# A change to a kernel

A Trainium2 kernel in raw Bass. Each change is traced through the code before it is run; then its result is given, and at the end why.

## The inputs

From the reference program:

~~~python
kernel_name = 'mk_seq_postln_d1_jaxref_r8_f10af3'
~~~

The reference program's inputs, by name, type and shape:

~~~text
L0_attn_x: float32 [4, 512, 128]
L0_attn_W_qkv: float32 [384, 128]
L0_attn_W_out: float32 [128, 128]
L0_ffn_gate_w: float32 [64, 128]
L0_ffn_gate_bias: float32 [64]
L0_ffn_Wg: float32 [64, 88, 128]
L0_ffn_Wu: float32 [64, 88, 128]
L0_ffn_Wd: float32 [64, 128, 88]
L0_ffn_Sg: float32 [176, 128]
L0_ffn_Su: float32 [176, 128]
L0_ffn_Sd: float32 [128, 176]
~~~

## The kernel

This version passes the check below. Parts that the changes do not touch are left out, as marked.

~~~python
from contextlib import ExitStack
import concourse.bass as bass
from concourse import mybir
TOK, E = 2048, 128
BATCH, SEQ = 4, 512
HEADS, HD = 16, 8
P = 128
NT = TOK // P
TPB = SEQ // P
NE, INTER = 64, 88
SHARED = 2 * INTER
GROUPS, TOPK, TOPG = 8, 8, 4
GE = NE // GROUPS
RSCALE = 2.5
SC = -(-SHARED // P)
RC = NE * INTER // P
NCH = SC + RC
QB = TOK // 512
HA = HD + 1
GH = 4
CW = 4 * P
C_CAUSAL = 0
C_HMASK = C_CAUSAL + P
C_BMASK = C_HMASK + GH
C_TRI = C_BMASK + HEADS * HA
C_IDENT = C_TRI + GROUPS * GROUPS
C_END = C_IDENT + P
def build(nc, x_tok, x_t, w_qkv, w_out, gate_w, gate_bias, w_chunks, consts, out):
    f32 = mybir.dt.float32
    f32r = mybir.dt.float32r
    ALU = mybir.AluOpType
    ACT = mybir.ActivationFunctionType
    AX = mybir.AxisListType
    ds = bass.ds
    ctx = ExitStack()
    with ctx:
        def sb(name, shape, dt=f32):
            return ctx.enter_context(nc.sbuf_tensor(name, shape, dt))
        def sem(name):
            return ctx.enter_context(nc.semaphore(name))
        xtok = sb("xtok", [P, NT, E])
        xt = sb("xt", [P, 4, P])
        wqkv = sb("wqkv", [P, 3 * E])
        wo = sb("wo", [P, E])
        gw = sb("gw", [P, NE])
        bias = sb("bias", [P, NE])
        cst = sb("cst", [P, C_END])
        causal = cst[:, C_CAUSAL:C_CAUSAL + P]
        hmask = cst[:, C_HMASK:C_HMASK + GH]
        bmask = cst[:, C_BMASK:C_BMASK + HEADS * HA]
        tri = cst[:, C_TRI:C_TRI + GROUPS * GROUPS]
        ident = cst[:, C_IDENT:C_IDENT + P]
        neg = sb("neg", [P, 4, 3 * P])
        fea = sb("fea", [P, 4, 3 * P])
        vaug = sb("vaug", [P, 4, HEADS, HA])
        qm = sb("qm", [P, 4, GH, P])
        am = sb("am", [P, 2, HEADS, P])
        sm = sb("sm", [P, 4, HEADS * HA])
        den = sb("den", [P, 2, HEADS])
        rden = sb("rden", [P, 2, HEADS])
        ao = sb("ao", [P, 2, E])
        aot = sb("aot", [P, 2, E])
        xa = sb("xa", [P, TPB, E])
# ... lines 64 to 102 left out
        mv2 = sb("mv2", [P, NT, 2])
        vare2 = sb("vare2", [P, NT])
        std2 = sb("std2", [P, NT])
        rstd2 = sb("rstd2", [P, NT])
        yo = xtok
        bank = [ctx.enter_context(nc.psum_tensor(f"bank{i}", [P, 512], f32)) for i in range(8)]
        pj, ob, sbk, tbk = bank[0], bank[1], bank[2], bank[3]
        att = bank[4:8]
        ou = bank[0:4]
        gbk = [bank[4], bank[7]]
        ubk, rbk = bank[5], bank[6]
        s_cst = sem("s_cst")
        s_xtok = sem("s_xtok")
        s_xt = [sem(f"s_xt{i}") for i in range(4)]
        s_ones = sem("s_ones")
        s_proj = sem("s_proj")
        s_min = sem("s_min")
        s_exp = sem("s_exp")
        s_elu = sem("s_elu")
        s_vev = sem("s_vev")
        s_qm = sem("s_qm")
        s_att = sem("s_att")
        s_mask = sem("s_mask")
        s_o = sem("s_o")
        s_st = sem("s_st")
        s_sm = sem("s_sm")
        s_den = sem("s_den")
        s_rden = sem("s_rden")
        s_ao = sem("s_ao")
        s_aot = sem("s_aot")
        s_aote = sem("s_aote")
        s_y = sem("s_y")
        s_xa = sem("s_xa")
# ... lines 136 to 164 left out
        s_d = sem("s_d")
# ... lines 166 to 177 left out
        def _(sp):
            def load_x(t, b, c):
                sp.dma_start(xt[:, c, :], x_t[:, ds(t * P, P)]).then_inc(s_xt[c], 16)
            for c in range(4):
                load_x(c, 0, c)
                if c == 0:
                    sp.dma_start(wqkv[:, :], w_qkv).then_inc(s_cst, 16)
                    sp.dma_start(cst[:, :], consts).then_inc(s_cst, 16)
            sp.dma_start(wo[:, :], w_out).then_inc(s_cst, 16)
            sp.dma_start(gw[:, :], gate_w).then_inc(s_cst, 16)
            sp.dma_start(bias[:, :], gate_bias).then_inc(s_cst, 16)
            sp.dma_start(xtok[:, :, :], x_tok).then_inc(s_xtok, 16)
            for ci in range(2):
                sp.dma_start(raw[:, ci, :], w_chunks[ci]).then_inc(s_raw[ci], 16)
            with sp.Fori(1, BATCH) as b:
                for c in range(4):
                    sp.wait_ge(s_proj, 4 * b + c - 3)
                    load_x(4 * b + c, b, c)
            with sp.Fori(1, NCH // 2) as i:
                for k in range(2):
                    sp.wait_ge(s_wh, 2 * i + k - 1)
                    sp.wait_ge(s_wl, 2 * i + k - 1)
                    sp.dma_start(raw[:, k, :], w_chunks[ds(2 * i + k, 1)].rearrange("a p n -> p (a n)"))\
                      .then_inc(s_raw[k], 16)
            for n in range(QB):
                sp.wait_ge(s_yo, 4 * (n + 1))
                sp.dma_start(out[:, 4 * n:4 * n + 4, :], yo[:, 4 * n:4 * n + 4, :]).then_inc(s_out, 16)
            sp.wait_ge(s_out, 16 * QB)
        @block.gpsimd
        def _(pool):
            for c in range(4):
                pool.memset(vaug[:, c, :, HD:HA], 1.0).then_inc(s_ones, 1)
            pool.sem_inc(s_x1l, 1)
            pool.wait_ge(s_cst, 80)
            def by_head(t, c):
                pool.wait_ge(s_elu, t + 1)
                nc.gpsimd.tensor_tensor(qm[:, c], fea[:, c, 0:P].unsqueeze(1).to_broadcast([P, GH, P]),
                                        hmask.unsqueeze(2).to_broadcast([P, GH, P]), ALU.mult)\
                    .then_inc(s_qm, 1)
            def finish(b):
                pool.wait_ge(s_x1, 4 * b + 4)
                nc.gpsimd.tensor_copy(x1[:, ds(4 * b, 4), :], x1s[:, :, :]).then_inc(s_x1c, 1)
                pool.wait_ge(s_x1te, b + 1)
                pool.wait_ge(s_x1h, b + 1)
                nc.gpsimd.tensor_tensor(x1tl[:, ds(512 * b, 512)], x1ts[:, :],
                                        x1th[:, ds(512 * b, 512)].bitcast(f32), ALU.subtract)\
                    .then_inc(s_x1l, 1)
            def batch(b, first, last):
                for c in range(4):
                    if not (last and c >= 2):
                        by_head(4 * b + c + 2, (c + 2) % 4)
                    if c == 1 and not first:
                        finish(b - 1)
            by_head(0, 0)
            by_head(1, 1)
            batch(0, True, False)
            with pool.Fori(1, BATCH - 1) as b:
                batch(b, False, False)
            batch(BATCH - 1, False, True)
            finish(BATCH - 1)
            def split_weights(ci, k, i):
                pool.wait_ge(s_wh, ci + 1)
                nc.gpsimd.tensor_tensor(wl[:, k, :], raw[:, k, 0:3 * P], wh[:, k, 0:3 * P].bitcast(f32),
                                        ALU.subtract).then_inc(s_wl, 1)
            def chunk(ci, k, last):
                for n in range(QB):
                    pool.wait_ge(s_hhi, 4 * ci + n + 1)
                    nc.gpsimd.tensor_tensor(hlo[:, n, :], hh[:, n, :], hhi[:, n, :].bitcast(f32),
                                            ALU.subtract).then_inc(s_hlo, 1)
                    if n == 2 and not last:
                        split_weights(ci + 1, 1 - k, 0)
            split_weights(0, 0, 0)
            for ci in range(SC):
                chunk(ci, ci % 2, False)
            with pool.Fori(1, NCH // 2 - 1) as i:
                for k in range(2):
                    chunk(2 * i + k, k, False)
            chunk(NCH - 2, 0, False)
            chunk(NCH - 1, 1, True)
        @block.scalar
        def _(act):
            act.wait_ge(s_ones, 4)
            def exps(t, c):
                act.wait_ge(s_min, t + 1)
                nc.scalar.activation(neg[:, c, :], neg[:, c, :], ACT.Exp).then_inc(s_exp, 1)
                act.wait_ge(s_elu, t + 1)
                nc.scalar.activation(vaug[:, c, :, 0:HD],
                                     pj[:, 3 * P:4 * P].rearrange("p (h d) -> p h d", h=HEADS), ACT.Copy)\
                    .then_inc(s_vev, 1)
            def out_transpose(t, k):
                act.wait_ge(s_aot, t + 1)
                nc.scalar.activation(aot[:, k, :], tbk[:, 0:P], ACT.Copy).then_inc(s_aote, 1)
            def deviation(b):
                act.wait_ge(s_vare, b + 1)
                nc.scalar.activation(std[:, :], vare[:, :], ACT.Sqrt).then_inc(s_std, 1)
            def finish(b):
                act.wait_ge(s_x1t, b + 1)
                act.wait_ge(s_x1l, b + 1)
                nc.scalar.activation(x1ts[:, :], tbk[:, :], ACT.Copy).then_inc(s_x1te, 1)
                nc.scalar.activation(x1th[:, ds(512 * b, 512)], tbk[:, :], ACT.Copy).then_inc(s_x1h, 1)
                act.wait_ge(s_lg, b + 1)
                nc.scalar.activation(lg[:, ds(4 * b, 4), :],
                                     tbk[:, 0:4 * NE].rearrange("p (c e) -> p c e", c=4), ACT.Copy)\
                    .then_inc(s_lge, 1)
            def batch(b, first, last):
                for c in range(4):
                    t = 4 * b + c
                    if not (last and c >= 2):
                        exps(t + 2, (c + 2) % 4)
                    if not (first and c == 0):
                        out_transpose(t - 1, (c + 1) % 2)
                    if c == 0 and not first:
                        deviation(b - 1)
                    if c == 1 and not first:
                        finish(b - 1)
            exps(0, 0)
            exps(1, 1)
            batch(0, True, False)
            with act.Fori(1, BATCH - 1) as b:
                batch(b, False, False)
            batch(BATCH - 1, False, True)
            out_transpose(NT - 1, 1)
            deviation(BATCH - 1)
            finish(BATCH - 1)
            act.wait_ge(s_lge, BATCH)
            nc.scalar.activation(sc[:, :, :], lg[:, :, :], ACT.Sigmoid).then_inc(s_sig, 1)
            def split_weights(ci, k, loaded):
                act.wait_ge(s_raw[k], loaded)
                nc.scalar.activation(wh[:, k, :], raw[:, k, :], ACT.Copy).then_inc(s_wh, 1)
            def upper(u, n):
                act.wait_ge(s_h, u + 1)
                nc.scalar.activation(hhi[:, n, :], hh[:, n, :], ACT.Copy).then_inc(s_hhi, 1)
            def chunk(ci, k, i, first, last):
                for n in range(QB):
                    u = 4 * ci + n
                    act.wait_ge(s_g, u + 1)
                    nc.scalar.activation(sg[:, n, :], gbk[n % 2][:, :], ACT.Silu).then_inc(s_silu, 1)
                    if not (first and n == 0):
                        upper(u - 1, (n + 3) % 4)
                    if n == 2 and not last:
                        if not first:
                            act.wait_ge(s_d, 4 * ci)
                        split_weights(ci + 1, 1 - k, 16 * (i + 1) if k == 0 else 16 * (i + 2))
            split_weights(0, 0, 16)
            chunk(0, 0, 0, True, False)
            chunk(1, 1, 0, False, False)
            for n in range(QB):
                act.wait_ge(s_rtt, n + 1)
                nc.scalar.activation(rt[:, 512 * n:512 * n + 512], rbk[:, :], ACT.Copy).then_inc(s_rte, 1)
            with act.Fori(1, NCH // 2 - 1) as i:
                for k in range(2):
                    chunk(2 * i + k, k, i, False, False)
# ... lines 330 to 332 left out
            for n in range(QB):
                act.wait_ge(s_d, 4 * NCH - 3 + n)
                nc.scalar.activation(osb[:, n, :], ou[n][:, :], ACT.Copy).then_inc(s_osb, 1)
            for n in range(QB):
                act.wait_ge(s_va2, n + 1)
                nc.scalar.activation(std2[:, 4 * n:4 * n + 4], vare2[:, 4 * n:4 * n + 4], ACT.Sqrt)\
                    .then_inc(s_sd2, 1)
        @block.vector
        def _(dve):
            V = nc.vector
            dve.wait_ge(s_cst, 80)
            def elu(t, c):
                dve.wait_ge(s_proj, t + 1)
                V.tensor_scalar(neg[:, c, :], pj[:, 0:3 * P], 0.0, None, ALU.min).then_inc(s_min, 1)
                dve.wait_ge(s_exp, t + 1)
                V.scalar_tensor_tensor(fea[:, c, :], pj[:, 0:3 * P], 0.0, neg[:, c, :], ALU.max, ALU.add)\
                    .then_inc(s_elu, 1)
            def mask(t, k):
                for g in range(4):
                    dve.wait_ge(s_att, 4 * t + g + 1)
                    V.tensor_tensor(am[:, k, GH * g:GH * g + GH, :],
                                    att[g][:, :].rearrange("p (h l) -> p h l", h=GH),
                                    causal.unsqueeze(1).to_broadcast([P, GH, P]), ALU.mult)\
                        .then_inc(s_mask, 1)
            def state(b, c):
                dve.wait_ge(s_st, 3 * b + c + 1)
                V.tensor_tensor(sm[:, c, :], sbk[:, 0:HEADS * HA], bmask, ALU.mult).then_inc(s_sm, 1)
            def divide(t, k):
                dve.wait_ge(s_o, t + 1)
                o = ob[:, 0:HEADS * HA].rearrange("p (h a) -> p h a", h=HEADS)
                V.tensor_scalar(den[:, k, :].unsqueeze(2), o[:, :, HD:HA], 1e-6, None, ALU.max).then_inc(s_den, 1)
                dve.wait_ge(s_den, t + 1)
                V.reciprocal(rden[:, k, :], den[:, k, :]).then_inc(s_rden, 1)
                dve.wait_ge(s_rden, t + 1)
                V.tensor_tensor(ao[:, k, :].rearrange("p (h d) -> p h d", h=HEADS), o[:, :, 0:HD],
                                rden[:, k, :].unsqueeze(2).to_broadcast([P, HEADS, HD]), ALU.mult)\
                    .then_inc(s_ao, 1)
            def residual(t, c):
                dve.wait_ge(s_y, t + 1)
                V.tensor_tensor(xa[:, c, :], tbk[:, P:2 * P], xtok[:, ds(t, 1), :].rearrange("p a e -> p (a e)"),
                                ALU.add).then_inc(s_xa, 1)
                dve.wait_ge(s_xa, t + 1)
                V.bn_stats(bns[:, c, :], xa[:, c, :]).then_inc(s_bn, 1)
            def finish_a(b):
                half = E // 2
                dve.wait_ge(s_bn, 4 * b + 4)
                V.tensor_tensor(st[:, :, 0:1], bns[:, :, 1:2], bns[:, :, 4:5], ALU.add).then_inc(s_mv, 1)
                V.tensor_tensor(st[:, :, 1:2], bns[:, :, 1:2], bns[:, :, 4:5], ALU.subtract).then_inc(s_mv, 1)
                V.tensor_tensor(st[:, :, 2:3], bns[:, :, 2:3], bns[:, :, 5:6], ALU.add).then_inc(s_mv, 1)
                dve.wait_ge(s_mv, 6 * b + 3)
                V.tensor_scalar(mean[:, :].unsqueeze(2), st[:, :, 0:1], 0.5, None, ALU.mult).then_inc(s_mv, 1)
                V.tensor_tensor(st[:, :, 3:4], st[:, :, 1:2], st[:, :, 1:2], ALU.mult).then_inc(s_mv, 1)
                V.tensor_scalar(st[:, :, 4:5], st[:, :, 2:3], 0.5 / half, 1e-5, ALU.mult, ALU.add).then_inc(s_mv, 1)
                dve.wait_ge(s_mv, 6 * b + 6)
                V.scalar_tensor_tensor(vare[:, :].unsqueeze(2), st[:, :, 3:4], 0.25, st[:, :, 4:5],
                                       ALU.mult, ALU.add).then_inc(s_vare, 1)
            def finish_b(b):
                dve.wait_ge(s_std, b + 1)
                V.reciprocal(rstd[:, :], std[:, :]).then_inc(s_rstd, 1)
                dve.wait_ge(s_rstd, b + 1)
                dve.wait_ge(s_x1l, b + 1)
                for c in range(4):
                    V.tensor_scalar(x1s[:, c, :], xa[:, c, :], mean[:, c:c + 1], rstd[:, c:c + 1],
                                    ALU.subtract, ALU.mult).then_inc(s_x1, 1)
            def batch(b, first, last):
                for c in range(4):
                    t = 4 * b + c
                    if not (last and c >= 2):
                        elu(t + 2, (c + 2) % 4)
                    if not (last and c == 3):
                        mask(t + 1, (c + 1) % 2)
                    if c == 0 and not first:
                        residual(t - 1, 3)
                        finish_a(b - 1)
                        finish_b(b - 1)
                    elif c:
                        residual(t - 1, c - 1)
                    divide(t, c % 2)
                    if c < 3:
                        state(b, c)
            elu(0, 0)
            elu(1, 1)
            dve.wait_ge(s_xtok, 16)
            mask(0, 0)
            batch(0, True, False)
            with dve.Fori(1, BATCH - 1) as b:
                batch(b, False, False)
            batch(BATCH - 1, False, True)
            residual(NT - 1, 3)
            finish_a(BATCH - 1)
            finish_b(BATCH - 1)
            steps = [0]
            def step(ins):
                steps[0] += 1
                ins.then_inc(s_rch, 1)
            def after():
                dve.wait_ge(s_rch, steps[0])
            def shared_unit(u):
                n = u % 4
                dve.wait_ge(s_silu, u + 1)
                dve.wait_ge(s_u, u + 1)
                V.tensor_tensor(hh[:, n, :], ubk[:, :], sg[:, n, :], ALU.mult).then_inc(s_h, 1)
            dve.wait_ge(s_sig, 1)
            sview = sfc[:, :, :].rearrange("p (t g) e -> p t (g e)", t=NT)
# ... lines 437 to 509 left out
            V.tensor_tensor(rw2[:, :, 1, :], sc[:, :, :], rw2[:, :, 0, :], ALU.subtract).then_inc(s_rw, 1)
            def chunk(ci):
                for n in range(QB):
                    u = 4 * ci + n
                    r = u - 4 * SC
                    dve.wait_ge(s_silu, u + 1)
                    dve.wait_ge(s_u, u + 1)
                    V.tensor_tensor(ug[:, n, :], ubk[:, :], sg[:, n, :], ALU.mult).then_inc(s_ug, 1)
                    dve.wait_ge(s_ug, r + 1)
                    dve.wait_ge(s_r, r + 1)
                    V.tensor_tensor(hh[:, n, :], rbk[:, :], ug[:, n, :], ALU.mult).then_inc(s_h, 1)
            with dve.Fori(1, NCH // 2) as i:
                for k in range(2):
                    chunk(2 * i + k)
            for n in range(QB):
                dve.wait_ge(s_ot, n + 1)
                q = slice(4 * n, 4 * n + 4)
                V.tensor_tensor(z[:, q, :], bank[4 + n][:, :].rearrange("p (c e) -> p c e", c=4), x1[:, q, :],
                                ALU.add).then_inc(s_z, 1)
                dve.wait_ge(s_z, n + 1)
                for t in range(4 * n, 4 * n + 4):
# ... lines 531 to 534 left out
                dve.wait_ge(s_mv2, 4 * n + 4)
                V.tensor_scalar(vare2[:, q].unsqueeze(2), mv2[:, q, 1:2], 1e-5, None, ALU.add).then_inc(s_va2, 1)
            for n in range(QB):
                q = slice(4 * n, 4 * n + 4)
# ... lines 539 to 541 left out
                for t in range(4 * n, 4 * n + 4):
                    V.tensor_scalar(yo[:, t, :], z[:, t, :], mv2[:, t, 0:1], rstd2[:, t:t + 1],
                                    ALU.subtract, ALU.mult).then_inc(s_yo, 1)
        @block.tensor
        def _(pe):
            mm = nc.tensor.matmul
            def project(t, c, nth, first):
                pe.wait_ge(s_xt[c], 16 * nth)
                if not first:
                    pe.wait_ge(s_elu, t)
                    pe.wait_ge(s_vev, t)
                mm(pj[:, 0:P], wqkv[:, 0:E], xt[:, c, :], start=True, stop=True)
                mm(pj[:, P:2 * P], wqkv[:, E:2 * E], xt[:, c, :], start=True, stop=True)
                mm(pj[:, 2 * P:4 * P], xt[:, c, :], wqkv[:, E:3 * E], start=True, stop=True).then_inc(s_proj, 1)
            def scores(t, c, first):
                pe.wait_ge(s_qm, t + 1)
                pe.wait_ge(s_elu, t + 1)
                for g in range(4):
                    if not first:
                        pe.wait_ge(s_mask, 4 * t + g - 3)
                    rows = slice(32 * g, 32 * g + 32)
                    mm(att[g][:, :], fea[rows, c, P:2 * P], qm[rows, c].rearrange("p h l -> p (h l)"),
                       start=True, stop=True).then_inc(s_att, 1)
            def sums(b, c, first):
                t = 4 * b + c
                pe.wait_ge(s_mask, 4 * t + 4)
                pe.wait_ge(s_vev, t + 1)
                if not first:
                    pe.wait_ge(s_ao, t)
                if c:
                    pe.wait_ge(s_sm, 3 * b + c)
                    mm(ob[:, 0:HEADS * HA], fea[:, c, 0:P], sm[:, c - 1, :], start=True, stop=False,
                       skip_group_check=True)
                for h in range(HEADS):
                    last = mm(ob[:, HA * h:HA * h + HA], am[:, c % 2, h, :], vaug[:, c, h, :],
                              start=(c == 0 and h == 0), stop=(h == HEADS - 1), skip_group_check=True)
                last.then_inc(s_o, 1)
                if c < 3:
                    if c == 0 and not first:
                        pe.wait_ge(s_sm, 3 * b)
                    elif c:
                        pe.wait_ge(s_sm, 3 * b + c)
                    mm(sbk[:, 0:HEADS * HA], fea[:, c, 2 * P:3 * P],
                       vaug[:, c].rearrange("p h a -> p (h a)"), start=(c == 0), stop=True,
                       skip_group_check=True).then_inc(s_st, 1)
            def output(t, k, first):
                pe.wait_ge(s_ao, t + 1)
                if not first:
                    pe.wait_ge(s_xa, t)
                nc.tensor.transpose(tbk[:, 0:P], ao[:, k, :], ident).then_inc(s_aot, 1)
                pe.wait_ge(s_aote, t + 1)
                mm(tbk[:, P:2 * P], aot[:, k, :], wo[:, :], start=True, stop=True).then_inc(s_y, 1)
            def finish(b):
                pe.wait_ge(s_x1, 4 * b + 4)
                for c in range(4):
                    last = nc.tensor.transpose(tbk[:, P * c:P * c + P], x1s[:, c, :], ident)
                last.then_inc(s_x1t, 1)
                pe.wait_ge(s_x1te, b + 1)
                pe.wait_ge(s_x1h, b + 1)
                for c in range(4):
                    last = mm(tbk[:, NE * c:NE * c + NE], x1ts[:, P * c:P * c + P], gw[:, :], start=True, stop=True)
                last.then_inc(s_lg, 1)
            def batch(b, first, last):
                for c in range(4):
                    t = 4 * b + c
                    if not (last and c >= 2):
                        project(t + 2, (c + 2) % 4, b + 1 + (c >= 2), False)
                    if not (last and c == 3):
                        scores(t + 1, (c + 1) % 4, False)
                    if c == 2 and not first:
                        pe.wait_ge(s_lge, b)
                    if not (first and c == 0):
                        output(t - 1, (c + 1) % 2, first and c == 1)
                    if c == 1 and not first:
                        pe.wait_ge(s_xa, t)
                        finish(b - 1)
                    sums(b, c, first and c == 0)
            pe.wait_ge(s_cst, 80)
            project(0, 0, 1, True)
            project(1, 1, 1, False)
            scores(0, 0, True)
            batch(0, True, False)
            with pe.Fori(1, BATCH - 1) as b:
                batch(b, False, False)
            batch(BATCH - 1, False, True)
            output(NT - 1, 1, False)
            finish(BATCH - 1)
            def product(dst, k, col, hi, lo, start, stop):
                mm(dst, wh[:, k, col:col + P], hi, start=start, stop=False, skip_group_check=True)
                mm(dst, wh[:, k, col:col + P], lo, start=False, stop=False, skip_group_check=True)
                return mm(dst, wl[:, k, col:col + P], hi, start=False, stop=stop, skip_group_check=True)
            def down(u, k, n, start):
                pe.wait_ge(s_hlo, u + 1)
                product(ou[n][:, :], k, 2 * P, hhi[:, n, :], hlo[:, n, :], start, True).then_inc(s_d, 1)
            def chunk(ci, k, routed, first_ever=False, first_routed=False, start_banks=False):
                pe.wait_ge(s_wh, ci + 1)
                pe.wait_ge(s_wl, ci + 1)
                for n in range(QB):
                    u = 4 * ci + n
                    r = u - 4 * SC
                    xs = slice(512 * n, 512 * n + 512)
                    if not (first_ever and n < 2):
                        pe.wait_ge(s_silu, u - 1)
                    product(gbk[n % 2][:, :], k, 0, x1th[:, xs], x1tl[:, xs], True, True).then_inc(s_g, 1)
                    if not routed or (first_routed and n == 0):
                        if not (first_ever and n == 0):
                            pe.wait_ge(s_h, u)
                    else:
                        pe.wait_ge(s_ug, r)
                    product(ubk[:, :], k, P, x1th[:, xs], x1tl[:, xs], True, True).then_inc(s_u, 1)
                    if routed:
                        pe.wait_ge(s_h, u)
                        mm(rbk[:, :], wh[:, k, 3 * P:4 * P], rt[:, xs], start=True, stop=True).then_inc(s_r, 1)
                    if not (first_ever and n < 2):
                        down(u - 2, k if n >= 2 else 1 - k, (n + 2) % 4,
                             first_ever or (start_banks and n < 2))
# ... lines 658 to 662 left out
            for n in range(QB):
                if n:
                    pe.wait_ge(s_rte, n)
                for c in range(4):
                    last = nc.tensor.transpose(rbk[:, P * c:P * c + P],
                                               rw2[:, 4 * n + c].rearrange("p a e -> p (a e)"), ident)
                last.then_inc(s_rtt, 1)
            pe.wait_ge(s_rte, QB)
            chunk(2, 0, True, first_routed=True)
# ... lines 672 to 677 left out
            for n in range(QB):
# ... lines 679 to 681 left out
                for c in range(4):
                    last = nc.tensor.transpose(bank[4 + n][:, P * c:P * c + P], osb[:, n, P * c:P * c + P], ident)
                last.then_inc(s_ot, 1)
def layouts(L0_attn_x, L0_attn_W_qkv, L0_attn_W_out, L0_ffn_gate_w, L0_ffn_gate_bias, L0_ffn_Wg, L0_ffn_Wu,
            L0_ffn_Wd, L0_ffn_Sg, L0_ffn_Su, L0_ffn_Sd):
    import numpy as np
    x = np.asarray(L0_attn_x).reshape(TOK, E)
    chunks = np.zeros((NCH, P, CW), np.float32)
    def rows_to_columns(w, first, count, at):
        full = np.zeros((count * P, E), np.float32)
        full[:w.shape[0]] = w
        chunks[first:first + count, :, at:at + P] = full.reshape(count, P, E).transpose(0, 2, 1)
# ... lines 694 to 699 left out
    chunks[0:SC, :, 2 * P:3 * P] = sd.reshape(SC, P, E)
    chunks[SC:, :, 2 * P:3 * P] = np.asarray(L0_ffn_Wd).transpose(0, 2, 1).reshape(RC, P, E)
    expert = np.arange(NE * INTER) // INTER
    pick = (np.arange(P)[:, None] % NE == expert[None, :]).astype(np.float32)
    chunks[SC:, :, 3 * P:4 * P] = pick.reshape(P, RC, P).transpose(1, 0, 2)
    cst = np.zeros((P, C_END), np.float32)
    p = np.arange(P)
    scale = float(HD) ** -0.5
    cst[:, C_CAUSAL:C_CAUSAL + P] = p[:, None] <= p[None, :]
    cst[:, C_HMASK:C_HMASK + GH] = (p[:, None] // HD % GH == np.arange(GH)[None, :]) * scale
    cst[:, C_BMASK:C_BMASK + HEADS * HA] = (p[:, None] // HD == np.arange(HEADS * HA)[None, :] // HA) * scale
    g = np.arange(GROUPS)
    cst[:, C_TRI:C_TRI + GROUPS * GROUPS] = (g[None, :] < g[:, None]).reshape(1, -1)
    cst[:, C_IDENT:C_IDENT + P] = p[:, None] == p[None, :]
    return {
        "x_tok": np.ascontiguousarray(x.reshape(NT, P, E).transpose(1, 0, 2)),
        "x_t": np.ascontiguousarray(x.T),
        "w_qkv": np.ascontiguousarray(np.asarray(L0_attn_W_qkv).T),
        "w_out": np.ascontiguousarray(np.asarray(L0_attn_W_out).T),
# ... lines 719 to 723 left out
def kernel(**inputs):
    import concourse.bacc as _bacc
    from concourse.bass_utils import run_bass_kernel_spmd as _run
    nc = _bacc.Bacc("TRN2", target_bir_lowering=False, num_devices=1)
    arrays, args = {}, []
    for name, a in layouts(**inputs).items():
        arrays[f"in_{name}"] = a
        args.append(nc.dram_tensor(f"in_{name}", a.shape, mybir.dt.from_np(a.dtype), kind="ExternalInput").ap())
    o = nc.dram_tensor("out_x", (BATCH, SEQ, E), mybir.dt.float32, kind="ExternalOutput").ap()
    build(nc, *args, o.rearrange("b (j p) e -> p (b j) e", p=P))
    r = _run(nc, [arrays], core_ids=[0])
    return r.results[0]["out_x"]
~~~

## The check

Each version is built for the chip and then run in the instruction-level simulator with its race detector on. The run must end, and the outputs must be finite and agree with the reference within bounds. A version can fail by a data race, a semaphore race, a deadlock, NaN or inf, wrong values, a read of memory that it has not written, or a refusal by the build. The simulator fills memory that was never written with NaN and refuses most reads of bytes that still belong to an earlier tile. The race detector takes semaphore waits and drains, with what follows from them, as order. Queue order serves between TensorE's matmuls and transposes, except in the row-tile case below; on another engine it does not order a compute instruction's write after an earlier compute instruction's read, whatever the distance. It also counts as data races, when nothing orders them, two engines on one PSUM bank and 32-partition quadrant, reads included; two matmuls from different row tiles of one tiling mode into one bank and quadrant; and two Pool instructions in which different Q7 cores both read or both write the same 16 partitions, the cores being counted from each operand's start partition. A wait on an engine's compute instruction covers its earlier compute instructions. Most reads of SBUF or PSUM bytes last written under another tensor's name are refused, padding included.

## Change 1, to the kernel above

~~~diff
--- before.py
+++ after.py
@@ -17,11 +17,11 @@
 NCH = SC + RC
 QB = TOK // 512
 HA = HD + 1
-GH = 4
+HP = HA * HD
+THIRDS = ((0, 6), (6, 5), (11, 5))
 CW = 4 * P
 C_CAUSAL = 0
-C_HMASK = C_CAUSAL + P
-C_BMASK = C_HMASK + GH
+C_BMASK = C_CAUSAL + P
 C_TRI = C_BMASK + HEADS * HA
 C_IDENT = C_TRI + GROUPS * GROUPS
 C_END = C_IDENT + P
@@ -46,15 +46,19 @@
         bias = sb("bias", [P, NE])
         cst = sb("cst", [P, C_END])
         causal = cst[:, C_CAUSAL:C_CAUSAL + P]
-        hmask = cst[:, C_HMASK:C_HMASK + GH]
         bmask = cst[:, C_BMASK:C_BMASK + HEADS * HA]
         tri = cst[:, C_TRI:C_TRI + GROUPS * GROUPS]
         ident = cst[:, C_IDENT:C_IDENT + P]
-        neg = sb("neg", [P, 4, 3 * P])
-        fea = sb("fea", [P, 4, 3 * P])
+        ex = sb("ex", [P, 4, 2 * E])
+        re = sb("re", [P, 4, 2 * E])
+        fea = sb("fea", [P, 4, 2 * E])
         vaug = sb("vaug", [P, 4, HEADS, HA])
-        qm = sb("qm", [P, 4, GH, P])
-        am = sb("am", [P, 2, HEADS, P])
+        pr = sb("pr", [P, 2, HEADS, HA, HD])
+        qs = sb("qs", [P, 2, HEADS, HA, HD])
+        hs = sb("hs", [P, 2, HEADS * HA, HD // 2])
+        qt = sb("qt", [P, 2, P])
+        num = sb("num", [P, 2, HEADS, HA])
+        nsum = sb("nsum", [P, 2, HEADS, HA])
         sm = sb("sm", [P, 4, HEADS * HA])
         den = sb("den", [P, 2, HEADS])
         rden = sb("rden", [P, 2, HEADS])
@@ -106,8 +110,8 @@
         rstd2 = sb("rstd2", [P, NT])
         yo = xtok
         bank = [ctx.enter_context(nc.psum_tensor(f"bank{i}", [P, 512], f32)) for i in range(8)]
-        pj, ob, sbk, tbk = bank[0], bank[1], bank[2], bank[3]
-        att = bank[4:8]
+        pj, sbk, ob, tbk = bank[0], bank[1], bank[2], bank[3]
+        cum = bank[4:7]
         ou = bank[0:4]
         gbk = [bank[4], bank[7]]
         ubk, rbk = bank[5], bank[6]
@@ -116,13 +120,18 @@
         s_xt = [sem(f"s_xt{i}") for i in range(4)]
         s_ones = sem("s_ones")
         s_proj = sem("s_proj")
-        s_min = sem("s_min")
-        s_exp = sem("s_exp")
-        s_elu = sem("s_elu")
+        s_ex = sem("s_ex")
+        s_re = sem("s_re")
+        s_fea = sem("s_fea")
         s_vev = sem("s_vev")
-        s_qm = sem("s_qm")
-        s_att = sem("s_att")
-        s_mask = sem("s_mask")
+        s_pr = sem("s_pr")
+        s_cum = sem("s_cum")
+        s_qs = sem("s_qs")
+        s_hs = sem("s_hs")
+        s_num = sem("s_num")
+        s_nsum = sem("s_nsum")
+        s_qt = sem("s_qt")
+        s_qte = sem("s_qte")
         s_o = sem("s_o")
         s_st = sem("s_st")
         s_sm = sem("s_sm")
@@ -208,12 +217,18 @@
             for c in range(4):
                 pool.memset(vaug[:, c, :, HD:HA], 1.0).then_inc(s_ones, 1)
             pool.sem_inc(s_x1l, 1)
-            pool.wait_ge(s_cst, 80)
-            def by_head(t, c):
-                pool.wait_ge(s_elu, t + 1)
-                nc.gpsimd.tensor_tensor(qm[:, c], fea[:, c, 0:P].unsqueeze(1).to_broadcast([P, GH, P]),
-                                        hmask.unsqueeze(2).to_broadcast([P, GH, P]), ALU.mult)\
-                    .then_inc(s_qm, 1)
+            def outer(t, c, k):
+                pool.wait_ge(s_fea, t + 1)
+                pool.wait_ge(s_vev, t + 1)
+                nc.gpsimd.tensor_tensor(
+                    pr[:, k], fea[:, c, E:2 * E].rearrange("p (h d) -> p h d", h=HEADS).unsqueeze(2)
+                    .to_broadcast([P, HEADS, HA, HD]),
+                    vaug[:, c].unsqueeze(3).to_broadcast([P, HEADS, HA, HD]), ALU.mult).then_inc(s_pr, 1)
+            def pairs(t, k):
+                pool.wait_ge(s_qs, 3 * t + 3)
+                v = qs[:, k].rearrange("p h a d -> p (h a) d")
+                nc.gpsimd.tensor_tensor(hs[:, k], v[:, :, 0:HD // 2], v[:, :, HD // 2:HD], ALU.add)\
+                    .then_inc(s_hs, 1)
             def finish(b):
                 pool.wait_ge(s_x1, 4 * b + 4)
                 nc.gpsimd.tensor_copy(x1[:, ds(4 * b, 4), :], x1s[:, :, :]).then_inc(s_x1c, 1)
@@ -224,12 +239,16 @@
                     .then_inc(s_x1l, 1)
             def batch(b, first, last):
                 for c in range(4):
+                    t = 4 * b + c
                     if not (last and c >= 2):
-                        by_head(4 * b + c + 2, (c + 2) % 4)
+                        outer(t + 2, (c + 2) % 4, c % 2)
+                    if not (last and c == 3):
+                        pairs(t + 1, (c + 1) % 2)
                     if c == 1 and not first:
                         finish(b - 1)
-            by_head(0, 0)
-            by_head(1, 1)
+            outer(0, 0, 0)
+            outer(1, 1, 1)
+            pairs(0, 0)
             batch(0, True, False)
             with pool.Fori(1, BATCH - 1) as b:
                 batch(b, False, False)
@@ -244,7 +263,7 @@
                     pool.wait_ge(s_hhi, 4 * ci + n + 1)
                     nc.gpsimd.tensor_tensor(hlo[:, n, :], hh[:, n, :], hhi[:, n, :].bitcast(f32),
                                             ALU.subtract).then_inc(s_hlo, 1)
-                    if n == 2 and not last:
+                    if n == 1 and not last:
                         split_weights(ci + 1, 1 - k, 0)
             split_weights(0, 0, 0)
             for ci in range(SC):
@@ -258,12 +277,15 @@
         def _(act):
             act.wait_ge(s_ones, 4)
             def exps(t, c):
-                act.wait_ge(s_min, t + 1)
-                nc.scalar.activation(neg[:, c, :], neg[:, c, :], ACT.Exp).then_inc(s_exp, 1)
-                act.wait_ge(s_elu, t + 1)
+                act.wait_ge(s_proj, t + 1)
+                nc.scalar.activation(ex[:, c, :], pj[:, 0:2 * E], ACT.Exp).then_inc(s_ex, 1)
+                nc.scalar.activation(re[:, c, :], pj[:, 0:2 * E], ACT.Relu).then_inc(s_re, 1)
                 nc.scalar.activation(vaug[:, c, :, 0:HD],
-                                     pj[:, 3 * P:4 * P].rearrange("p (h d) -> p h d", h=HEADS), ACT.Copy)\
+                                     pj[:, 2 * E:3 * E].rearrange("p (h d) -> p h d", h=HEADS), ACT.Copy)\
                     .then_inc(s_vev, 1)
+            def query(t, k):
+                act.wait_ge(s_qt, t + 1)
+                nc.scalar.activation(qt[:, k, :], tbk[:, 2 * P:3 * P], ACT.Copy).then_inc(s_qte, 1)
             def out_transpose(t, k):
                 act.wait_ge(s_aot, t + 1)
                 nc.scalar.activation(aot[:, k, :], tbk[:, 0:P], ACT.Copy).then_inc(s_aote, 1)
@@ -284,6 +306,8 @@
                     t = 4 * b + c
                     if not (last and c >= 2):
                         exps(t + 2, (c + 2) % 4)
+                    if not (last and c == 3):
+                        query(t + 1, (c + 1) % 2)
                     if not (first and c == 0):
                         out_transpose(t - 1, (c + 1) % 2)
                     if c == 0 and not first:
@@ -292,6 +316,7 @@
                         finish(b - 1)
             exps(0, 0)
             exps(1, 1)
+            query(0, 0)
             batch(0, True, False)
             with act.Fori(1, BATCH - 1) as b:
                 batch(b, False, False)
@@ -310,14 +335,14 @@
             def chunk(ci, k, i, first, last):
                 for n in range(QB):
                     u = 4 * ci + n
+                    if n == 2 and not last:
+                        if not first:
+                            act.wait_ge(s_d, 4 * ci)
+                        split_weights(ci + 1, 1 - k, 16 * (i + 1) if k == 0 else 16 * (i + 2))
                     act.wait_ge(s_g, u + 1)
                     nc.scalar.activation(sg[:, n, :], gbk[n % 2][:, :], ACT.Silu).then_inc(s_silu, 1)
                     if not (first and n == 0):
                         upper(u - 1, (n + 3) % 4)
-                    if n == 2 and not last:
-                        if not first:
-                            act.wait_ge(s_d, 4 * ci)
-                        split_weights(ci + 1, 1 - k, 16 * (i + 1) if k == 0 else 16 * (i + 2))
             split_weights(0, 0, 16)
             chunk(0, 0, 0, True, False)
             chunk(1, 1, 0, False, False)
@@ -342,24 +367,31 @@
             V = nc.vector
             dve.wait_ge(s_cst, 80)
             def elu(t, c):
-                dve.wait_ge(s_proj, t + 1)
-                V.tensor_scalar(neg[:, c, :], pj[:, 0:3 * P], 0.0, None, ALU.min).then_inc(s_min, 1)
-                dve.wait_ge(s_exp, t + 1)
-                V.scalar_tensor_tensor(fea[:, c, :], pj[:, 0:3 * P], 0.0, neg[:, c, :], ALU.max, ALU.add)\
-                    .then_inc(s_elu, 1)
-            def mask(t, k):
-                for g in range(4):
-                    dve.wait_ge(s_att, 4 * t + g + 1)
-                    V.tensor_tensor(am[:, k, GH * g:GH * g + GH, :],
-                                    att[g][:, :].rearrange("p (h l) -> p h l", h=GH),
-                                    causal.unsqueeze(1).to_broadcast([P, GH, P]), ALU.mult)\
-                        .then_inc(s_mask, 1)
+                dve.wait_ge(s_re, t + 1)
+                V.scalar_tensor_tensor(fea[:, c, :], ex[:, c, :], 1.0, re[:, c, :], ALU.min, ALU.add)\
+                    .then_inc(s_fea, 1)
+            def times_q(t, c, k):
+                for j, (h0, m) in enumerate(THIRDS):
+                    dve.wait_ge(s_cum, 3 * t + j + 1)
+                    V.tensor_tensor(qs[:, k, h0:h0 + m],
+                                    cum[j][:, 0:HP * m].rearrange("p (h a d) -> p h a d", h=m, a=HA),
+                                    fea[:, c, HD * h0:HD * (h0 + m)].rearrange("p (h d) -> p h d", h=m)
+                                    .unsqueeze(2).to_broadcast([P, m, HA, HD]), ALU.mult).then_inc(s_qs, 1)
             def state(b, c):
                 dve.wait_ge(s_st, 3 * b + c + 1)
                 V.tensor_tensor(sm[:, c, :], sbk[:, 0:HEADS * HA], bmask, ALU.mult).then_inc(s_sm, 1)
-            def divide(t, k):
-                dve.wait_ge(s_o, t + 1)
-                o = ob[:, 0:HEADS * HA].rearrange("p (h a) -> p h a", h=HEADS)
+            def divide(t, b, c, k):
+                dve.wait_ge(s_hs, t + 1)
+                V.tensor_reduce(num[:, k].rearrange("p h a -> p (h a)"), hs[:, k], AX.X, ALU.add)\
+                    .then_inc(s_num, 1)
+                dve.wait_ge(s_num, t + 1)
+                o = num[:, k]
+                if c:
+                    dve.wait_ge(s_o, 3 * b + c)
+                    V.tensor_tensor(nsum[:, k], ob[:, 0:HEADS * HA].rearrange("p (h a) -> p h a", h=HEADS),
+                                    num[:, k], ALU.add).then_inc(s_nsum, 1)
+                    dve.wait_ge(s_nsum, 3 * b + c)
+                    o = nsum[:, k]
                 V.tensor_scalar(den[:, k, :].unsqueeze(2), o[:, :, HD:HA], 1e-6, None, ALU.max).then_inc(s_den, 1)
                 dve.wait_ge(s_den, t + 1)
                 V.reciprocal(rden[:, k, :], den[:, k, :]).then_inc(s_rden, 1)
@@ -397,23 +429,23 @@
             def batch(b, first, last):
                 for c in range(4):
                     t = 4 * b + c
+                    divide(t, b, c, c % 2)
                     if not (last and c >= 2):
                         elu(t + 2, (c + 2) % 4)
                     if not (last and c == 3):
-                        mask(t + 1, (c + 1) % 2)
+                        times_q(t + 1, (c + 1) % 4, (c + 1) % 2)
+                    if c < 3:
+                        state(b, c)
                     if c == 0 and not first:
                         residual(t - 1, 3)
                         finish_a(b - 1)
                         finish_b(b - 1)
                     elif c:
                         residual(t - 1, c - 1)
-                    divide(t, c % 2)
-                    if c < 3:
-                        state(b, c)
             elu(0, 0)
             elu(1, 1)
+            times_q(0, 0, 0)
             dve.wait_ge(s_xtok, 16)
-            mask(0, 0)
             batch(0, True, False)
             with dve.Fori(1, BATCH - 1) as b:
                 batch(b, False, False)
@@ -548,46 +580,41 @@
             def project(t, c, nth, first):
                 pe.wait_ge(s_xt[c], 16 * nth)
                 if not first:
-                    pe.wait_ge(s_elu, t)
                     pe.wait_ge(s_vev, t)
-                mm(pj[:, 0:P], wqkv[:, 0:E], xt[:, c, :], start=True, stop=True)
-                mm(pj[:, P:2 * P], wqkv[:, E:2 * E], xt[:, c, :], start=True, stop=True)
-                mm(pj[:, 2 * P:4 * P], xt[:, c, :], wqkv[:, E:3 * E], start=True, stop=True).then_inc(s_proj, 1)
-            def scores(t, c, first):
-                pe.wait_ge(s_qm, t + 1)
-                pe.wait_ge(s_elu, t + 1)
-                for g in range(4):
+                mm(pj[:, 0:3 * E], xt[:, c, :], wqkv[:, :], start=True, stop=True).then_inc(s_proj, 1)
+            def running(t, k, first):
+                pe.wait_ge(s_pr, t + 1)
+                for j, (h0, m) in enumerate(THIRDS):
                     if not first:
-                        pe.wait_ge(s_mask, 4 * t + g - 3)
-                    rows = slice(32 * g, 32 * g + 32)
-                    mm(att[g][:, :], fea[rows, c, P:2 * P], qm[rows, c].rearrange("p h l -> p (h l)"),
-                       start=True, stop=True).then_inc(s_att, 1)
+                        pe.wait_ge(s_qs, 3 * t + j - 2)
+                    mm(cum[j][:, 0:HP * m], causal, pr[:, k, h0:h0 + m].rearrange("p h a d -> p (h a d)"),
+                       start=True, stop=True).then_inc(s_cum, 1)
+            def query(t, c, read):
+                pe.wait_ge(s_fea, t + 1)
+                if read is not None:
+                    pe.wait_ge(s_xa, read)
+                nc.tensor.transpose(tbk[:, 2 * P:3 * P], fea[:, c, 0:E], ident).then_inc(s_qt, 1)
             def sums(b, c, first):
                 t = 4 * b + c
-                pe.wait_ge(s_mask, 4 * t + 4)
-                pe.wait_ge(s_vev, t + 1)
-                if not first:
-                    pe.wait_ge(s_ao, t)
                 if c:
+                    pe.wait_ge(s_qte, t + 1)
                     pe.wait_ge(s_sm, 3 * b + c)
-                    mm(ob[:, 0:HEADS * HA], fea[:, c, 0:P], sm[:, c - 1, :], start=True, stop=False,
-                       skip_group_check=True)
-                for h in range(HEADS):
-                    last = mm(ob[:, HA * h:HA * h + HA], am[:, c % 2, h, :], vaug[:, c, h, :],
-                              start=(c == 0 and h == 0), stop=(h == HEADS - 1), skip_group_check=True)
-                last.then_inc(s_o, 1)
+                    if not (first and c == 1):
+                        pe.wait_ge(s_nsum, 3 * b + c - 1)
+                    mm(ob[:, 0:HEADS * HA], qt[:, c % 2, :], sm[:, c - 1, :], start=True, stop=True)\
+                        .then_inc(s_o, 1)
                 if c < 3:
                     if c == 0 and not first:
                         pe.wait_ge(s_sm, 3 * b)
-                    elif c:
-                        pe.wait_ge(s_sm, 3 * b + c)
-                    mm(sbk[:, 0:HEADS * HA], fea[:, c, 2 * P:3 * P],
+                    elif c == 0:
+                        pe.wait_ge(s_vev, t + 1)
+                        pe.wait_ge(s_fea, t + 1)
+                    mm(sbk[:, 0:HEADS * HA], fea[:, c, E:2 * E],
                        vaug[:, c].rearrange("p h a -> p (h a)"), start=(c == 0), stop=True,
                        skip_group_check=True).then_inc(s_st, 1)
-            def output(t, k, first):
+            def output(t, k, later):
                 pe.wait_ge(s_ao, t + 1)
-                if not first:
-                    pe.wait_ge(s_xa, t)
+                pe.wait_ge(s_qte, later)
                 nc.tensor.transpose(tbk[:, 0:P], ao[:, k, :], ident).then_inc(s_aot, 1)
                 pe.wait_ge(s_aote, t + 1)
                 mm(tbk[:, P:2 * P], aot[:, k, :], wo[:, :], start=True, stop=True).then_inc(s_y, 1)
@@ -606,25 +633,27 @@
                     t = 4 * b + c
                     if not (last and c >= 2):
                         project(t + 2, (c + 2) % 4, b + 1 + (c >= 2), False)
-                    if not (last and c == 3):
-                        scores(t + 1, (c + 1) % 4, False)
+                    sums(b, c, first)
                     if c == 2 and not first:
                         pe.wait_ge(s_lge, b)
+                    if not (last and c == 3):
+                        query(t + 1, (c + 1) % 4, None if first and c < 2 else t - 1)
+                        running(t + 1, (c + 1) % 2, False)
                     if not (first and c == 0):
-                        output(t - 1, (c + 1) % 2, first and c == 1)
+                        output(t - 1, (c + 1) % 2, NT if last and c == 3 else t + 2)
                     if c == 1 and not first:
                         pe.wait_ge(s_xa, t)
                         finish(b - 1)
-                    sums(b, c, first and c == 0)
             pe.wait_ge(s_cst, 80)
             project(0, 0, 1, True)
             project(1, 1, 1, False)
-            scores(0, 0, True)
+            query(0, 0, None)
+            running(0, 0, True)
             batch(0, True, False)
             with pe.Fori(1, BATCH - 1) as b:
                 batch(b, False, False)
             batch(BATCH - 1, False, True)
-            output(NT - 1, 1, False)
+            output(NT - 1, 1, NT)
             finish(BATCH - 1)
             def product(dst, k, col, hi, lo, start, stop):
                 mm(dst, wh[:, k, col:col + P], hi, start=start, stop=False, skip_group_check=True)
@@ -705,8 +734,7 @@
     cst = np.zeros((P, C_END), np.float32)
     p = np.arange(P)
     scale = float(HD) ** -0.5
-    cst[:, C_CAUSAL:C_CAUSAL + P] = p[:, None] <= p[None, :]
-    cst[:, C_HMASK:C_HMASK + GH] = (p[:, None] // HD % GH == np.arange(GH)[None, :]) * scale
+    cst[:, C_CAUSAL:C_CAUSAL + P] = (p[:, None] <= p[None, :]) * scale
     cst[:, C_BMASK:C_BMASK + HEADS * HA] = (p[:, None] // HD == np.arange(HEADS * HA)[None, :] // HA) * scale
     g = np.arange(GROUPS)
     cst[:, C_TRI:C_TRI + GROUPS * GROUPS] = (g[None, :] < g[:, None]).reshape(1, -1)
~~~

### Trace

1. Hunks in order.
 - Constants: `GH` and `hmask` go; `HP`=72 and `THIRDS` arrive.
 - Buffers: `neg`, `qm`, `am` go; `ex`, `re`, `pr`, `qs`, `hs`, `qt`, `num`, `nsum` arrive; `fea` becomes [P,4,256].
 - PSUM: `sbk` is bank 1, `ob` bank 2, `cum` banks 4 to 6, and `tbk` (bank 3) gains columns 2P:3P.
 - Semaphores: six go, eleven arrive.
 - Pool: `outer` and `pairs` replace `by_head`; `split_weights` moves to n == 1.
 - ACT: `exps` reads `pj` directly, `query` is new, and `split_weights` moves ahead of the n == 2 Silu.
 - DVE: `times_q` replaces `mask`, `divide` adds a reduce and a sum, and `batch` now puts `divide` first and `residual` last.
 - PE: `running` and `query` replace `scores`; `sums` moves before them; `output` loses `pe.wait_ge(s_xa, t)` and gains `pe.wait_ge(s_qte, later)`.
 - Host: `causal` carries `scale`.

2. Is the arithmetic the same? `min(exp x, 1) + relu x` equals `exp(min(x,0)) + max(x,0)`. `causal` as lhsT gives, at token l, the scaled sum over s ≤ l of k[s,h,d]·v[s,h,a]. Multiplying by q and adding over d (4+4, then a reduce of 4) gives the masked product. The earlier-tile part is `qt`ᵀ·`sm`, scaled by `bmask`. The values agree.

3. Shapes and space. 72·6 = 432 and 72·5 = 360 fp32 columns each fit a bank's 512. `pj` takes 384. The Pool operands are in SBUF only, with at most three free dims. Removed bytes: 6144+6144+8192+16384 = 36864. Added: 3·4096+9216+9216+4608+1024+1152+1152 = 38656. `cst` drops 16. Growth is 1776 bytes; the total cannot be formed, since lines 64 to 102 are left out.

4. Does `outer(t)` overwrite `pr[k]` before `running(t-2)` has read it? It waits `s_vev` t+1, so ACT `exps(t)`, so `project(t)`, issued in PE iteration t-2. `running(t-2)` is in iteration t-3. Ordered. The `vaug` ones reach Pool through `act.wait_ge(s_ones, 4)` and then `s_vev`.

5. `fea[c]` rewritten by `elu(t)`: its `s_re` wait leads to `project(t)`, which follows `query(t-4)`, `sums(t-4)` and `running(t-3)`. The last waits `s_qs` 3(t-3), so `times_q(t-4)` is finished too. `ex` and `re` at t-4 are covered by `query(t-2)` waiting `s_fea` t-1.

6. `qs[k]`: `times_q(t)` follows `divide(t-1)`, which waited `s_hs` t, so `pairs(t-2)` is done. Its read of new `fea` is ordered because `running(t)` follows `query(t)`, which waits `s_fea` t+1. `hs`, `num`, `nsum`, `den`: `pairs(t)` waits on `times_q(t)`, after DVE `divide(t-1)`; `divide(t)` then waits `s_hs`. Every reuse is covered.

7. `ob`: `sums` at c = 2, b = 1 waits `s_nsum` 4, the read at c = 1; at c = 1 it waits 3, the end of batch 0. `sbk`: the c = 1 write waits `s_sm` 3b+1. Both closed.

8. Deadlock? DVE iteration t starts with `divide(t)`, needing `pairs(t)` and `sums(t)`. `pairs(t)` needs `times_q(t)` from DVE iteration t-1. `sums(t)` needs `s_sm` from `state` in iteration t-1. `outer(t+1)` needs `elu(t+1)`, also iteration t-1. No cycle.

9. `tbk` is one bank shared by PE writes, ACT reads and DVE `residual` reads. The old `output(t)` waited `s_xa` t, that is, `residual(t-1)`. What replaces it? In PE iteration t', `query(t'+1, …, t-1)` waits `s_xa` t'-1, so `residual(t'-2)` is done before `output(t'-1)` writes. Middle trip t' = 6: `query(7)` waits `s_xa` 5, so `residual(4)` is finished, and `output(5)` follows. First batch: t' = 2 waits 1, t' = 3 waits 2, and t' = 1 has no earlier output. `output` waits `s_qte` t'+2, which also ends ACT's read. Those trips close.

10. Last trip, b = 3, c = 3, t' = 15: `if not (last and c == 3)` skips `query`. `output(14, 0, NT)` then waits `s_ao` 15 and `s_qte` 16. Is `residual(13)` covered? DVE iteration 14 is `divide(14)`, `times_q(15)`, `state(3,2)`, `residual(13, 1)`. `s_ao` 15 comes from `divide(14)`, before `residual(13)`. `s_qte` 16 leads to PE `query(15)`, whose wait was `s_xa` 13, only `residual(12)`.

11. Other PE waits in iteration 15: `project` is skipped; `sums(3,3)` waits `s_qte` 16, `s_sm` 12 (`state(3,2)`, still before `residual(13)`) and `s_nsum` 11 (`divide(14)`). The `s_lge` wait is for c == 2 and `pe.wait_ge(s_xa, t)` for c == 1. Nothing orders `residual(13)` reading `tbk[:, P:2 * P]` before `transpose(tbk[:, 0:P], …)` of tile 14. The Trainium skill's PSUM page says two engines in one bank and quadrant at once collide even at disjoint columns.

12. The same for `output(15)`, after the batch. It waits `s_ao` 16, from `divide(15)`, first in DVE iteration 15; `residual(14)` comes later in that iteration. `s_qte` 16 is already met. So the transpose of tile 15 and the DVE read of tile 14 are unordered, and the matmul into `tbk[:, P:2 * P]` may overwrite y(14) before it is read. In `output(15)`, `s_aote` 16 is ACT only and adds no wait on DVE. In the previous version `residual` ran before `divide`, and the `s_xa` wait stood in `output`.

13. The moved weight splits: ACT waits `s_d` 4ci, met by `down(4ci-1)` at PE n = 1, which needs `s_hlo` 4ci from the previous chunk. Pool at n = 1 waits `s_wh` ci+2, issued by ACT before the n = 2 Silu. No cycle, and `wl` is rewritten after its last reader. Closed.

14. Weighing: the arithmetic, shapes and most reuse distances hold. The unordered accesses of steps 10 and 12 do not depend on the schedule, since no wait chain joins `residual(13)` or `residual(14)` to the next PE write of bank 3. The forecast is a data race on `tbk` at the end of the last batch.

Verdict before the run: it fails with a data race (chance of passing: 5 in 100).

### Result

The version failed with a data race.

~~~text
PsumBankConflict: PSUM bank conflict (core 0): PE WRITE(bank3) and the earlier Activation READ(bank3) both use PSUM bank 3, partitions 0-31, and nothing orders them: the earlier instruction is Activation instruction #7 and engine PE is only synchronized with Activation instructions through #6.
Prior Instruction I-391 : ACT Activation wait:S[s_qt]>=1 out=[dt.float32@qt_set:[[256, 128], [1, 128]]] in=[dt.float32@bank3_set+256:[[512, 128], [1, 128]], 0, 1, 0] func=ActivationFunctionType.Copy  update:S[s_qte]++1
Current Instruction I-1480 :  PE Matmult wait:S[s_fea]>=2 out=[dt.float32@bank3_set+256:[[512, 128], [1, 128]]] in=[dt.float32@cst_set+336:[[464, 128], [1, 128]], dt.float32@fea_set+256:[[1024, 128], [1, 128]]] start_tensor_calc=True stop_tensor_calc=True is_transpose=True tile_size=(128, 128) tile_position=(0, 0)  update:S[s_qt]++1
~~~

## Trying a fix

The message names ACT instruction #7, `query(0, 0)` copying `tbk[:, 2 * P:3 * P]`, and the PE transpose of `query(1, …)` that rewrites those columns. PE is ordered only through ACT #6, the last copy of `exps(1, 1)`. In the first trip `sums(0, 0)` has no `s_qte` wait and `read` is None, so the new `query` call waits only `s_fea` 2. Later calls inherit the order from `sums` or `output`. The repair must supply `s_qte` t + 1 before `query(t + 1, …)`. The same slip stands at steps 10 and 12: the last two outputs write bank 3 without waiting for `residual(13)` and `residual(14)`, so they need `s_xa` 14 and 15. Waits at the PE call sites keep the new order of work.

~~~diff
--- before.py
+++ after.py
@@ -638,7 +638,10 @@
                         pe.wait_ge(s_lge, b)
                     if not (last and c == 3):
+                        pe.wait_ge(s_qte, t + 1)
                         query(t + 1, (c + 1) % 4, None if first and c < 2 else t - 1)
                         running(t + 1, (c + 1) % 2, False)
                     if not (first and c == 0):
+                        if last and c == 3:
+                            pe.wait_ge(s_xa, t - 1)
                         output(t - 1, (c + 1) % 2, NT if last and c == 3 else t + 2)
                     if c == 1 and not first:
@@ -654,4 +657,5 @@
                 batch(b, False, False)
             batch(BATCH - 1, False, True)
+            pe.wait_ge(s_xa, NT - 1)
             output(NT - 1, 1, NT)
             finish(BATCH - 1)
~~~

`s_qte` t + 1 ends ACT's copy of tile t before the next transpose. `s_xa` 14 and 15 end the two uncovered residual reads. No cycle arises: `residual(13)` needs `output(13)`, `residual(14)` needs `output(14)`, and each precedes its new wait. DVE reuse of `xa` is covered by the self-waits in `divide`. The remaining risk is in left-out lines or a count elsewhere, which seems small. Chance of passing: 88 in 100.

The patched version passed the check.

The run confirms that the first fault is gone and no other remains for the check; the patched version was not run on a chip. The patch cures the fault. It gives up the overlaps that the faults had opened: `query(1)`, and `running(1)` behind it, now wait for ACT's copy of tile 0, and `output(14)` and `output(15)` wait for `residual(13)` and `residual(14)`. In later trips `s_qte` t + 1 already held. No run tested the two `s_xa` waits alone, so the second fault rests on the code.

## Why change 1 failed

The deciding rule, from the message and the Trainium skill's PSUM page, is that two engines on one bank and quadrant must be ordered, reads included. Before the change bank 3 held no query columns: apart from the copies in `finish`, ACT copied only `tbk[:, 0:P]` in this phase's tile loop, and `output` waited for `s_aote` and `s_xa`.

The second fault falls under the same rule, with DVE's `residual` as the reader. The old `output` carried `pe.wait_ge(s_xa, t)` itself, and `residual` stood before `divide`.

On a chip. That page says an overlap raises `PSUM_COLLISION` (status 1004), and colliding reads mostly get wrong data. The copied values of tile 0 are themselves never used, since `sums` reads `qt` only for c ≥ 1.

The trace in hindsight. The trace reached the outcome by another cause than the reported one. Its deciding steps 10 to 12 find that `residual(13)` and `residual(14)` are not ordered before `output(14)` and `output(15)`. By the code this is a real second fault, but no run shows it alone; the patched version removes it with `pe.wait_ge(s_xa, t - 1)` before `output(14)` and `pe.wait_ge(s_xa, NT - 1)` before `output(15)`.

Step 9 treated `s_qte` only through `output` ("which also ends ACT's read") and never tested the first trip, where no `output` runs.

Step 14 forecasts "a data race on `tbk` at the end of the last batch". By the code that race is there, but the forecast is incomplete: the reported one is in the first trip of the first batch. The space sum, 1776 bytes, recounts correctly.

To carry over. When a change adds an access to a shared PSUM bank in raw Bass, or moves one or drops its wait, check what orders it against the other engines' accesses to that bank, in the middle trips and in the first and last trips separately, where the conditional waits (`if c:`, a skipped `output`, a skipped `query`) drop out.
